# A change to a kernel

A Trainium2 kernel in raw Bass. Each change is traced through the code before it is run; then its result is given, and at the end why.

## The inputs

From the reference program:

~~~python
kernel_name = 'mk_flamingo_gated_d1_seqx_r4_180e52'
~~~

The reference program's inputs, by name, type and shape:

~~~text
x: float32 [8, 512, 256]
ctx_768: float32 [8, 512, 192]
g_xattn: float32 [1]
g_ffn: float32 [1]
L0_xattn_Wq: float32 [256, 256]
L0_xattn_Wk: float32 [256, 192]
L0_xattn_Wv: float32 [256, 192]
L0_xattn_Wo: float32 [256, 256]
L0_xattn_bo: float32 [256]
L0_ffn_router_ln_scale: float32 [256]
L0_ffn_router_ln_bias: float32 [256]
L0_ffn_router_w: float32 [8, 256]
L0_ffn_router_b: float32 [8]
L0_ffn_expert_ln_scale: float32 [8, 256]
L0_ffn_expert_ln_bias: float32 [8, 256]
L0_ffn_w1: float32 [8, 1024, 256]
L0_ffn_b1: float32 [8, 1024]
L0_ffn_w2: float32 [8, 256, 1024]
L0_ffn_b2: float32 [8, 256]
~~~

## The kernel

This version passes the check below. Parts that the changes do not touch are left out, as marked.

~~~python
from contextlib import ExitStack
import concourse.bass as bass
from concourse import mybir
ALU = mybir.AluOpType
ACT = mybir.ActivationFunctionType
AX = mybir.AxisListType
F32 = mybir.dt.float32
F16 = mybir.dt.float16
I32 = mybir.dt.int32
P = 128
W_SCALE = 64.0
LN_EPS, LN2_EPS = 1e-5, 1e-6
FAR_BELOW = -3.0e38
# ... lines 14 to 16 left out
def build(nc, x, ctxT, g_xattn, g_ffn, WqT, WkT, WvT, WoT, bo, rls, rlb, rwT, rb, els, elb, w1T, b1, w2T, b2, out):
    B, S, D = x.shape
    DKV = ctxT.shape[1]
    E, _, H = w1T.shape
    HEADS, HD = 4, D // 4
    T = B * S
    NT_TOK = S // P
    DC = D // P
    KVP = DKV // 2
    HC = H // P
    NT = (2 * T) // TILE + E - 1
    REGION = T + TILE
# ... lines 29 to 40 left out
    def bc(ap1, n):
        return ap1.rearrange("(a d) -> a d", a=1).to_broadcast([n, ap1.shape[0]])
    with ExitStack() as stack:
        def sb(name, shape, dt=F32):
            return stack.enter_context(nc.sbuf_tensor(name, shape, dt))
# ... lines 46 to 51 left out
        def take(n_bytes, dt=F32):
            at = used[0]
            used[0] += n_bytes
            assert used[0] <= E * HC * D * 4
            v = arena[:, at // 4:(at + n_bytes) // 4]
# ... lines 57 to 106 left out
        before = sb("before", [P, P], F16)
# ... lines 108 to 112 left out
        rbias = sb("rbias", [P, E])
# ... lines 114 to 120 left out
        code = sb("code", [P, NT_TOK, E])
        code_i = sb("code_i", [P, NT_TOK, E], I32)
        region_i, region_f = sb("region_i", [P, E], I32), sb("region_f", [P, E])
        base = sb("base", [P, E])
        tok_i, tok_f = sb("tok_i", [P, T // P], I32), sb("tok_f", [P, T // P])
        pad_i = sb("pad_i", [P, 2], I32)
        pad_rows = sb("pad_rows", [P, 2, ROW])
        logit, logit2 = sb("logit", [P, NT_TOK, E]), sb("logit2", [P, NT_TOK, E])
        hot1, hot2 = sb("hot1", [P, NT_TOK, E]), sb("hot2", [P, NT_TOK, E])
        hot16 = sb("hot16", [P, NT_TOK, E], F16)
        tmp8 = sb("tmp8", [P, NT_TOK, E])
        top = sb("top", [P, 8, NT_TOK])
        place = sb("place", [P, NT_TOK, E])
        slot_f, slot_i = sb("slot_f", [P, 2, NT_TOK]), sb("slot_i", [P, 2, NT_TOK], I32)
        tile_i, tile_f = sb("tile_i", [P, NT], I32), sb("tile_f", [P, NT])
        cnt_i, cnt_f = sb("cnt_i", [P, E], I32), sb("cnt_f", [P, E])
        cum, one8 = sb("cum", [P, E]), sb("one8", [P, E])
        past, past_n = sb("past", [P, NT, E]), sb("past_n", [P, NT, E])
        tab = sb("tab", [P, 4, NT])
        tile_expert, tile_row = sb("tile_expert", [P, NT], I32), sb("tile_row", [P, NT], I32)
        pad_at = sb("pad_at", [P, E], I32)
        psum = stack.enter_context(nc.psum_tensor("psum", [P, 8, 512], F32))
        bank_s = [psum[:, i, :] for i in (0, 1)]
        bank_t = [psum[:, i, :] for i in (2, 3)]
        bank_o = [psum[:, i, :] for i in (4, 5)]
        bank_m = [psum[:, i, :] for i in (6, 7)]
        bank_h = [psum[:, i, :] for i in (0, 1, 2, 3)]
        bank_y = [psum[:, i, :] for i in (4, 5)]
        bank_z = psum[:, 6, :]
        small_in = sem("small_in")
        wqkvo_in = [sem(f"wqkvo_in{i}") for i in range(2)]
        x_loaded, ctx_loaded, xres_loaded = sem("x_loaded"), sem("ctx_loaded"), sem("xres_loaded")
        stage_in = [sem(f"stage_in{i}") for i in range(2)]
        const_pool, const_dve = sem("const_pool"), sem("const_dve")
        gates_done, gates_tanh, rbias_mm, rbias_done = sem("gates_done"), sem("gates_tanh"), sem("rbias_mm"), sem("rbias_done")
        wqkvo_hi, wqkvo_lo = sem("wqkvo_hi"), sem("wqkvo_lo")
        ln_stats, ln_done, ln_step = sem("ln_stats"), sem("ln_done"), sem("ln_step")
        ctx_hi_done, ctx_lo_done = sem("ctx_hi_done"), sem("ctx_lo_done")
        res_ready = sem("res_ready")
        side_mm, side_hi, side_done = sem("side_mm"), sem("side_hi"), sem("side_done")
        turned_hi, turned_copied, turned_lo = sem("turned_hi"), sem("turned_copied"), sem("turned_lo")
        score_mm, max_done, exp_done = sem("score_mm"), sem("max_done"), sem("exp_done")
        pT_mm, pT_hi_done, pT_lo_done, pv_mm = sem("pT_mm"), sem("pT_hi_done"), sem("pT_lo_done"), sem("pv_mm")
        on_done, q_placed, k_placed = sem("on_done"), sem("q_placed"), sem("k_placed")
        x_scale_ready, z_scale_ready = sem("x_scale_ready"), sem("z_scale_ready")
        x2_stored = sem("x2_stored")
        z_stats = sem("z_stats")
        z_done, z_step = sem("z_done"), sem("z_step")
        dve, chain = sem("dve"), sem("chain")
        masked, gap_sub, inv_done, gate_step = sem("masked"), sem("gap_sub"), sem("inv_done"), sem("gate_step")
        x_bn, z_bn = sem("x_bn"), sem("z_bn")
        gap_done, gap_exp = sem("gap_done"), sem("gap_exp")
        rows_ready, rows_sent = sem("rows_ready"), sem("rows_sent")
        stage_scaled, stage_hi, stage_lo = sem("stage_scaled"), sem("stage_hi"), sem("stage_lo")
        w2_hi_done, w2_lo_done = sem("w2_hi_done"), sem("w2_lo_done")
        pads_ready, pads_sent, tables = sem("pads_ready"), sem("pads_sent"), sem("tables")
        rows_in = [sem(f"rows_in{i}") for i in range(2)]
        zT_mm, z_aff_done, z_hi_done, z_lo_done = sem("zT_mm"), sem("z_aff_done"), sem("z_hi_done"), sem("z_lo_done")
        h_mm, gelu_done, h_hi_done, h_lo_done = sem("h_mm"), sem("gelu_done"), sem("h_hi_done"), sem("h_lo_done")
        y_mm, y_done, y_added = sem("y_mm"), sem("y_done"), sem("y_added")
        out_stored = sem("out_stored")
# ... lines 182 to 189 stand in the diff
        class Step:
            def __init__(self, name, bank, n, k, hi, bank_before, needs):
                self.name, self.unit, self.bank, self.n, self.k, self.hi = name, UNIT_OF[name], bank, n, k, hi
                self.kind, self.half = name.rstrip("01"), int(name[-1]) if name[-1].isdigit() else 0
                self.bank_before, self.needs = bank_before, needs
        def numbered(names, n0, turned0, own0, hi0):
            steps, turned, own, hi, at = [], turned0, own0, hi0, {}
            for i, name in enumerate(names):
                is_turned = name.rstrip("01") in TURNED
                before = steps[i - 2] if i > 1 else None
                bank_before = (before.kind in TURNED, before.k + 1) if before else (False, own0 - 1 + i)
                at[name] = (is_turned, (turned if is_turned else own) + 1)
                steps.append(Step(name, i % 2, n0 + i, turned if is_turned else own, hi, bank_before, at.get(NEEDS.get(name))))
                turned += is_turned
                own += not is_turned
                hi += name.rstrip("01") in ("oT", "q", "k", "v")
            return steps
        FIRST = numbered(PRE, 0, 0, 0, 0)
        LAST = numbered(POST, 16 * B - 8, 4 * B - 2, 12 * B - 6, 8 * B - 2)
        def steps_of(b):
            if isinstance(b, int) and b == 0:
                return numbered(PRE, 8, 2, 6, 6)
            names = POST if isinstance(b, int) and b == B - 1 else BOTH
            return numbered(names, b * 16, b * 4, b * 12, b * 8 + 4)
        def wait(eng, s, n):
            if not isinstance(n, int) or n > 0:
                eng.wait_ge(s, n)
        def settle(eng):
            eng.sem_inc(settled, 1)
        def over_batches(eng, body):
            body(0, 0)
            with eng.Fori(0, (B - 2) // 2) as i:
                body(i * 2 + 1, 1)
                body(i * 2 + 2, 0)
            body(B - 1, (B - 1) % 2)
        def over_tiles(eng, body):
            body(0, 0)
            with eng.Fori(0, (NT - 3) // 2) as i:
                body(i * 2 + 1, 1)
                body(i * 2 + 2, 0)
        PIECES = E * DC
        PIECE_BYTES = E * HC * D * 4 // PIECES
        AFTER_PRE, AFTER_EVEN = BEFORE_QKV // PIECE_BYTES, EARLY // PIECE_BYTES
        assert B % 2 == 0 and PIECES == 2 * B
        W1_UNITS = {False: (5, 13), True: (0, 1)}
        W2_FIRST_UNIT = 5
        def w2_piece(n, low):
            at = (n // 2) * 2 * HC * D + low * HC * D + (n % 2) * H
            return arena16[:, at:at + H]
        SMALL_LOADS = 11
        Q_DMAS, K_DMAS = 16 * 4, 16 * 8
        block = stack.enter_context(nc.Block())
        @block.sync
        def _(sp):
            sp.dma_start(x_in, x_v[0]).then_inc(x_loaded, 16)
            sp.dma_start(ctx_in[0:KVP], ctx_v[0]).then_inc(ctx_loaded, 16)
            sp.dma_start(stage[0][:, 0:512].rearrange("p (c n) -> p c n", c=DC), WqT.rearrange("(c p) n -> p c n", p=P)).then_inc(wqkvo_in[0], 16)
# ... lines 247 to 252 left out
            sp.dma_start(rbias[:, :], bc(rb, P)).then_inc(small_in, 16)
# ... lines 254 to 264 left out
            def batch(b, par):
                if not (isinstance(b, int) and b == B - 1):
# ... lines 267 to 281 left out
                final = isinstance(b, int) and b == B - 1
# ... lines 283 to 296 left out
                if not final:
                    place(steps_of(b), "k", 1 - par)
                    place(steps_of(b), "q", 1 - par)
# ... lines 300 to 305 left out
            def place(steps, kind, par):
# ... lines 307 to 309 left out
                for dst, placed, rows in where:
                    for row, src in zip(rows, (two_hi[kind], two_lo[kind])):
                        for i in range(2):
                            sp.dma_start(dst[par][row:row + HD, i:HEADS:2, :], src[i * HD:(i + 1) * HD, :, :]).then_inc(placed, 16)
# ... lines 314 to 317 left out
            place(FIRST, "k", 0)
            place(FIRST, "q", 0)
# ... lines 320 to 322 left out
            store_x2(B - 1)
# ... lines 324 to 326 left out
            for e in range(E):
                at = sp.value_load(pad_at[0:1, e:e + 1], min_val=e * REGION, max_val=e * REGION + T)
                sp.dma_start(rows_dram[bass.ds(at, TILE), :].rearrange("(s p) n -> p s n", p=P), pad_rows[:, :, :]).then_inc(pads_sent, 16)
            sp.wait_ge(tables, 2)
            sp.wait_ge(pads_sent, 16 * (2 + E))
            sp.wait_ge(rows_sent, 16 * 2 * NT_TOK * B)
            def load_rows(j, par):
                at = sp.value_load(tile_row[0:1, j:j + 1] if isinstance(j, int) else tile_row[0:1, bass.ds(j, 1)], min_val=0, max_val=E * REGION)
                sp.dma_start(rows_r[par][:, :, :], rows_dram[bass.ds(at, TILE), :].rearrange("(s p) n -> p s n", p=P)).then_inc(rows_in[par], 16)
# ... lines 336 to 343 left out
            sp.wait_ge(x2_stored, 16 * B)
# ... lines 345 to 348 left out
        def _(pool):
# ... lines 350 to 354 left out
            pool.iota(code_i[:, :, :], pattern=[[0, NT_TOK], [-1, E]], base=E, channel_multiplier=0).then_inc(const_pool, 1)
            pool.iota(region_i[:, :], pattern=[[REGION, E]], base=0, channel_multiplier=0).then_inc(const_pool, 1)
            pool.iota(tok_i[:, :], pattern=[[P, T // P]], base=0, channel_multiplier=1).then_inc(const_pool, 1)
            pool.iota(tile_i[:, :], pattern=[[1, NT]], base=0, channel_multiplier=0).then_inc(const_pool, 1)
            pool.iota(pad_i[:, :], pattern=[[P, 2]], base=T, channel_multiplier=1).then_inc(const_pool, 1)
            pool.wait_ge(const_pool, 10)
            pool.affine_select(out=ident[:, :], in_=ident[:, :], compare_op=ALU.not_equal, fill=1.0, base=0,
                               pattern=[[-1, P]], channel_multiplier=1).then_inc(const_pool, 1)
            pool.affine_select(out=before[:, :], in_=before[:, :], compare_op=ALU.is_gt, fill=0.0, base=0,
# ... lines 364 to 369 left out
            def scale_of_x(b):
                pool.wait_ge(ln_stats, b + 1)
                settle(pool)
                pool.tensor_tensor(rs[:, 8, :], mv[:, 0, :, 0], minus[:, :], ALU.mult)
                link(ln_step, b * 2 + 1, pool.tensor_scalar(rs[:, 0, :], mv[:, 0, :, 1], LN_EPS, None, ALU.add))
                link(ln_step, b * 2 + 2, pool.tensor_tensor(rs[:, 1, :], rs[:, 0, :], half[:, :], ALU.pow))
                pool.tensor_tensor(rs[:, 9, :], rs[:, 8, :], rs[:, 1, :], ALU.mult).then_inc(x_scale_ready, 1)
# ... lines 377 to 379 left out
            def residual(b):
                pool.wait_ge(xres_loaded, 16 * (b + 1))
                pool.tensor_tensor(x2, x2, tanh_bo[:, :].unsqueeze(1).to_broadcast([P, NT_TOK, D]), ALU.add).then_inc(res_ready, 1)
            def scale_of_z(b):
# ... lines 384 to 387 left out
                pool.tensor_tensor(rs[:, 10, :], mv[:, 1, :, 0], minus[:, :], ALU.mult)
                link(z_step, c + 1, pool.tensor_scalar(rs[:, 2, :], var, LN_EPS, None, ALU.add))
                link(z_step, c + 2, pool.tensor_tensor(rs[:, 3, :], rs[:, 2, :], half[:, :], ALU.pow))
                link(z_step, c + 3, pool.tensor_tensor(rs[:, 4, :], rs[:, 3, :], rs[:, 3, :], ALU.mult))
                link(z_step, c + 4, pool.tensor_tensor(rs[:, 5, :], rs[:, 4, :], var, ALU.mult))
                link(z_step, c + 5, pool.tensor_scalar(rs[:, 5, :], rs[:, 5, :], LN2_EPS, None, ALU.add))
                link(z_step, c + 6, pool.tensor_tensor(rs[:, 6, :], rs[:, 5, :], half[:, :], ALU.pow))
                link(z_step, c + 7, pool.tensor_tensor(rs[:, 7, :], rs[:, 3, :], rs[:, 6, :], ALU.mult))
                pool.tensor_tensor(rs[:, 11, :], rs[:, 10, :], rs[:, 7, :], ALU.mult).then_inc(z_scale_ready, 1)
# ... lines 397 to 420 left out
            def batch(b, par):
                first, final = isinstance(b, int) and b == 0, isinstance(b, int) and b == B - 1
# ... lines 423 to 428 left out
                if not first:
# ... lines 430 to 435 left out
                if not first:
# ... lines 437 to 439 left out
                if not first:
                    scatter(b - 1)
            over_batches(pool, batch)
            scale_of_z(B - 1)
# ... lines 444 to 446 left out
            scatter(B - 1)
            pool.wait_ge(x2_stored, 16 * B)
            def add_rows(j, par):
# ... lines 450 to 453 left out
                for s in range(2):
                    pool.indirect_dma_start(acc_dram[:, :], bass.IndirectOffsetOnAxis(ap=y_idx[par][:, s:s + 1], axis=0),
                                            y_out[par][:, s, :], None, compute_op=ALU.add).then_inc(y_added, 16)
# ... lines 457 to 462 left out
        def _(act):
# ... lines 464 to 471 left out
            def side(step, b, par):
                if step.kind in ("out", "logits", "prefix"):
                    return
                act.wait_ge(side_mm, step.n + 1)
                c, src = step.half, bank_m[step.bank]
                if step.kind in TURNED:
                    act.activation({"xT": xT_hi, "zT": zrT_hi}[step.kind][:, c, :], src, ACT.Copy).then_inc(turned_hi, 1)
                    wait(act, turned_lo, step.k - 1)
                    act.activation(turned[step.half], src, ACT.Copy).then_inc(turned_copied, 1)
                elif step.kind == "oT":
                    act.activation(oT_hi[:, c, :], src, ACT.Copy).then_inc(side_hi, 1)
                elif step.kind == "v":
                    act.activation(v_hi[par][:, 2 * c:2 * c + 2, :].rearrange("p j d -> p (j d)"), src, ACT.Copy, scale=1.0 / W_SCALE).then_inc(side_hi, 1)
                else:
                    if not (isinstance(b, int) and b == 0):
                        act.wait_ge(*((q_placed, Q_DMAS * b) if step.kind == "q" else (k_placed, K_DMAS * b)))
                    act.activation(two_hi[step.kind][:, c, :], src, ACT.Copy, scale=(QSCALE if step.kind == "q" else 1.0) / W_SCALE).then_inc(side_hi, 1)
            def normalise_x(b):
                act.wait_ge(x_scale_ready, b + 1)
                for j in range(NT_TOK):
                    last = act.activation(xn[:, j, :], x_in[:, j, :], ACT.Identity, bias=rs[:, 9, j:j + 1], scale=rs[:, 1, j:j + 1])
                last.then_inc(ln_done, 1)
            def normalise_z(b):
                act.wait_ge(z_scale_ready, b + 1)
                for j in range(NT_TOK):
                    last = act.activation(rows_w[:, j, 0:D], x2[:, j, :], ACT.Identity, bias=rs[:, 11, j:j + 1], scale=rs[:, 7, j:j + 1])
                last.then_inc(z_done, 1)
            def w2_high(n):
                if n == 0:
                    act.wait_ge(ln_done, B)
                    act.wait_ge(ctx_lo_done, B)
                    act.wait_ge(side_mm, 16 * (B - 1))
                elif n == AFTER_PRE:
                    act.wait_ge(pv_mm, (B - 1) * UNITS)
                elif n == AFTER_EVEN:
                    act.wait_ge(pv_mm, B * UNITS)
                act.wait_ge(stage_in[n % 2], 16 * (PIECES // 2 + n // 2 + 1))
                act.activation(w2_piece(n, 0), stage[n % 2][:, :], ACT.Copy, scale=W_SCALE).then_inc(w2_hi_done, 1)
            def exponentials(b, u):
                g, t, j = b * UNITS + u, u % 2, u // HEADS
                act.wait_ge(max_done, g + 1)
                wait(act, pT_mm, g - 1)
                if u % HEADS == 0:
                    wait(act, on_done, b * NT_TOK + j - 1)
                act.activation(prob[t], bank_s[t], ACT.Exp, bias=neg_max[:, t:t + 1],
                               accum_out=p_sum[:, j % 2, u % HEADS:u % HEADS + 1]).then_inc(exp_done, 1)
            def batch(b, par):
                first, final = isinstance(b, int) and b == 0, isinstance(b, int) and b == B - 1
                for u in range(UNITS):
                    g, t = b * UNITS + u, u % 2
                    if u < UNITS - 1:
                        exponentials(b, u + 1)
                    elif not final:
                        exponentials(b + 1, 0)
                    act.wait_ge(pT_mm, g + 1)
                    wait(act, pv_mm, g - 1)
                    act.activation(pT_hi[t], bank_t[t], ACT.Copy).then_inc(pT_hi_done, 1)
                    for step in steps_of(b):
                        if int(step.unit) == u:
                            side(step, b - 1 if step.name in POST else b + 1, 1 - par)
                    if u == 0 and not final:
                        ctx_high(b + 1)
                    if u == 6 and not final:
                        normalise_x(b + 1)
                    if u == 9 and not first:
                        normalise_z(b - 1)
                    if u in W1_UNITS[final]:
                        s = W1_UNITS[final].index(u)
                        n = b * 2 + s
                        act.wait_ge(stage_in[s], b * 16 + 16)
                        act.activation(stage[s][:, :], stage[s][:, :], ACT.Copy, scale=W_SCALE).then_inc(stage_scaled, 1)
                        act.wait_ge(stage_scaled, n + 1)
                        act.activation(w1_hi[:, n * H:(n + 1) * H] if isinstance(n, int) else w1_hi[:, bass.ds(n * H, H)],
                                       stage[s][:, :], ACT.Copy).then_inc(stage_hi, 1)
                    if final and 0 <= u - W2_FIRST_UNIT < AFTER_EVEN:
                        w2_high(u - W2_FIRST_UNIT)
                    if u == 14 and not first:
                        gap(b - 1)
            def gap(b):
                act.wait_ge(gap_done, b + 1)
                act.activation(top[:, 5, :], top[:, 4, :], ACT.Exp).then_inc(gap_exp, 1)
            ctx_high(0)
            normalise_x(0)
            for step in FIRST:
                side(step, 0, 0)
            exponentials(0, 0)
            over_batches(act, batch)
            for step in LAST:
                if step.name == "zT0":
                    normalise_z(B - 1)
                side(step, B - 1, (B - 1) % 2)
                if step.name in ("oT1", "zT1"):
                    for n in range(2):
                        w2_high(AFTER_EVEN + n + (0 if step.name == "oT1" else 2))
            gap(B - 1)
            for n in range(AFTER_EVEN + 4, PIECES):
                w2_high(n)
            act.wait_ge(tables, 2)
            def rows_high(j):
                act.wait_ge(z_aff_done, j + 1)
                act.activation(z_hi[:, :, :], z_aff[:, :, :], ACT.Copy).then_inc(z_hi_done, 1)
            def gelus(j):
                e = act.value_load(tile_expert[0:1, j:j + 1] if isinstance(j, int) else tile_expert[0:1, bass.ds(j, 1)], min_val=0, max_val=E - 1)
                for m in range(HC // 2):
                    act.wait_ge(h_mm, j * 4 + m + 1)
                    wait(act, h_lo_done, (j - 1) * 4 + m + 1)
                    for i in range(2):
                        hc = 2 * m + i
                        last = act.activation(hid[:, m, i * TILE:(i + 1) * TILE], bank_h[m][:, i * TILE:(i + 1) * TILE], ACT.Gelu,
                                              bias=b1_s[:, bass.ds(e * HC + hc, 1)], scale=1.0 / W_SCALE)
                    last.then_inc(gelu_done, 1)
            rows_high(0)
            gelus(0)
            rows_high(1)
            def tile(j):
                gelus(j + 1)
                rows_high(j + 2)
            with act.Fori(0, NT - 2) as i:
                tile(i)
            gelus(NT - 1)
        @block.tensor
        def _(pe):
            def products(dst, pairs, start=True, stop=True):
                for i, (a, b_) in enumerate(pairs):
                    last = pe.matmul(dst, a, b_, start=start and i == 0, stop=stop and i == len(pairs) - 1)
# ... lines 597 to 599 left out
            def side(step, b, par):
                dst, c, kind = bank_m[step.bank], step.half, step.kind
# ... lines 602 to 606 left out
                if kind in ("xT", "oT", "zT"):
                    if kind == "xT":
                        pe.wait_ge(ln_done, b + 1)
                        src = xn
                    elif kind == "oT":
                        pe.wait_ge(on_done, (b + 1) * NT_TOK)
                        src = o_n[par]
                    else:
                        pe.wait_ge(z_done, b + 1)
                        src = rows_w
                    for j in range(NT_TOK):
                        last = pe.transpose(dst[:, j * P:(j + 1) * P], src[:, j, c * P:(c + 1) * P], ident[:, :])
                elif kind in ("q", "k"):
                    if step.name == "k0":
# ... lines 621 to 644 left out
                elif kind == "logits":
# ... lines 646 to 695 left out
            def batch(b, par):
                first, final = isinstance(b, int) and b == 0, isinstance(b, int) and b == B - 1
                for u in range(UNITS):
# ... lines 699 to 704 left out
                    for step in steps_of(b):
                        if step.unit == u:
# ... lines 707 to 709 left out
                    elif not first:
                        weigh(g - 1, UNITS - 1, 1 - par, b - 1)
                    for step in steps_of(b):
                        if step.unit == u + 0.5:
                            side(step, b - 1 if step.name in POST else b + 1, 1 - par)
            over_batches(pe, batch)
            weigh(B * UNITS - 1, UNITS - 1, (B - 1) % 2, B - 1)
            for st in LAST:
                side(st, B - 1, (B - 1) % 2)
# ... lines 719 to 727 left out
            def hidden(j, e):
                pe.wait_ge(z_lo_done, j + 1)
                for m in range(HC // 2):
                    wait(pe, gelu_done, (j - 1) * 4 + m + 1)
                    for i in range(2):
                        pairs = []
                        for c in range(DC):
                            at = e * (DC * H) + c * H + (2 * m + i) * P
                            pairs += three(w1_hi[:, bass.ds(at, P)], w1_lo[:, bass.ds(at, P)], z_hi[:, c, :], z_lo[:, c, :])
# ... lines 737 to 751 left out
            pe.wait_ge(side_done, 12 * B)
# ... lines 753 to 762 left out
            hidden(NT - 1, expert_of(NT - 1))
            back(NT - 2, expert_of(NT - 2), (NT - 2) % 2)
            back(NT - 1, expert_of(NT - 1), (NT - 1) % 2)
        @block.vector
        def _(v):
            v.memset(ones[:, :], 1.0).then_inc(dve, 1)
            v.memset(one8[:, :], 1.0).then_inc(dve, 1)
            v.wait_ge(const_pool, 10)
            v.tensor_copy(code[:, :, :], code_i[:, :, :]).then_inc(dve, 1)
            v.tensor_copy(region_f[:, :], region_i[:, :]).then_inc(dve, 1)
            v.tensor_copy(base[:, :], region_i[:, :]).then_inc(dve, 1)
            v.tensor_copy(tok_f[:, :], tok_i[:, :]).then_inc(dve, 1)
            v.tensor_copy(tile_f[:, :], tile_i[:, :]).then_inc(dve, 1)
            v.tensor_copy(pad_rows[:, :, D + COL_TOKEN], pad_i[:, :]).then_inc(pads_ready, 1)
            v.wait_ge(small_in, 16 * SMALL_LOADS)
            for k in range(DC):
                v.tensor_copy(rlb_bc[:, k, :], rlb_s[:, k:k + 1].to_broadcast([P, P])).then_inc(dve, 1)
                v.tensor_scalar(rw_sc[:, k, :], rw_raw[:, k, :], rls_s[:, k:k + 1], W_SCALE, ALU.mult, ALU.mult).then_inc(dve, 1)
            v.wait_ge(dve, 11)
            v.tensor_copy(rw_hi[:, :, :], rw_sc[:, :, :]).then_inc(dve, 1)
            v.wait_ge(dve, 12)
            v.tensor_tensor(rw_lo[:, :, :], rw_sc[:, :, :], rw_hi[:, :, :], ALU.subtract).then_inc(const_dve, 1)
            v.wait_ge(gates_tanh, 2)
            v.tensor_scalar(gxw[:, :], gx[:, :], 1.0 / W_SCALE, None, ALU.mult).then_inc(dve, 1)
            v.tensor_scalar(tanh_bo[:, :], tanh_bo[:, :], gx[:, 0:1], None, ALU.mult).then_inc(gates_done, 1)
            def x_stats(b, j):
                if j == 0:
                    v.wait_ge(x_loaded, 16 * (b + 1))
                    wait(v, ln_done, b)
                v.bn_stats(stats[:, 0, j, :], x_in[:, j, :]).then_inc(x_bn, 1)
                if j == NT_TOK - 1:
                    v.wait_ge(x_bn, (b + 1) * NT_TOK)
                    settle(v)
                    for i in range(NT_TOK):
                        last = v.bn_aggr(mv[:, 0, i, :], stats[:, 0, i, :])
                    last.then_inc(ln_stats, 1)
            def z_statistics(b, n):
                v.wait_ge(side_done, n)
                for j in range(NT_TOK):
                    last = v.bn_stats(stats[:, 1, j, :], x2[:, j, :])
                last.then_inc(z_bn, 1)
                v.wait_ge(z_bn, b + 1)
                settle(v)
                for j in range(NT_TOK):
                    last = v.bn_aggr(mv[:, 1, j, :], stats[:, 1, j, :])
                last.then_inc(z_stats, 1)
            v.wait_ge(dve, 13)
            for j in range(NT_TOK):
                x_stats(0, j)
            for i, (hi, lo, src) in enumerate([
                    (wq_hi, wq_lo, stage[0][:, 0:512]), (wo_hi, wo_lo, stage[0][:, 512:1024]),
                    (wk_hi, wk_lo, stage[1][0:KVP, 0:512]), (wv_hi, wv_lo, stage[1][0:KVP, 512:1024])]):
                v.wait_ge(wqkvo_in[i // 2], 32)
                v.tensor_scalar(hi[:, :, :].rearrange("p c n -> p (c n)"), src, W_SCALE, None, ALU.mult).then_inc(wqkvo_hi, 1)
                v.wait_ge(wqkvo_hi, i + 1)
                v.scalar_tensor_tensor(out=lo[:, :, :].rearrange("p c n -> p (c n)"), in0=src, scalar=W_SCALE,
                                       in1=hi[:, :, :].rearrange("p c n -> p (c n)"), op0=ALU.mult, op1=ALU.subtract).then_inc(wqkvo_lo, 1)
# ... lines 820 to 853 stand in the diff
                chained(c + 2, v.reciprocal(top[:, 6, :], top[:, 6, :]))
                chained(c + 3, v.tensor_scalar(top[:, 6, :], top[:, 6, :], gf[:, 0:1], None, ALU.mult))
                chained(c + 4, v.tensor_tensor(rows_w[:, :, D + COL_G2], top[:, 6, :], top[:, 5, :], ALU.mult))
# ... lines 857 to 879 stand in the diff
                    half_of = x2[:, 2 * c:2 * c + 2, :].rearrange("p j d -> p (j d)")
                    v.scalar_tensor_tensor(out=half_of, in0=src, scalar=gxw[:, 0:1], in1=half_of, op0=ALU.mult, op1=ALU.add).then_inc(side_done, 1)
                    return
                v.wait_ge(side_hi, step.hi + 1)
                if kind == "oT":
                    v.tensor_tensor(oT_lo[:, c, :], src, oT_hi[:, c, :], ALU.subtract).then_inc(side_done, 1)
                elif kind == "v":
                    h, l = (t[par][:, 2 * c:2 * c + 2, :].rearrange("p j d -> p (j d)") for t in (v_hi, v_lo))
                    v.scalar_tensor_tensor(out=l, in0=src, scalar=1.0 / W_SCALE, in1=h, op0=ALU.mult, op1=ALU.subtract).then_inc(side_done, 1)
                else:
                    v.scalar_tensor_tensor(out=two_lo[kind][:, c, :], in0=src, scalar=(QSCALE if kind == "q" else 1.0) / W_SCALE, in1=two_hi[kind][:, c, :],
                                           op0=ALU.mult, op1=ALU.subtract).then_inc(side_done, 1)
            for st in FIRST:
                side(st, 0, 0)
            def batch(b, par):
                first, final = isinstance(b, int) and b == 0, isinstance(b, int) and b == B - 1
                for u in range(UNITS):
# ... lines 897 to 902 stand in the diff
                        normalise(b, u // HEADS - 1, par)
                    elif u == 0 and not first:
                        normalise(b - 1, NT_TOK - 1, 1 - par)
                    if final and 0 <= u - W2_FIRST_UNIT < AFTER_EVEN:
# ... lines 907 to 917 stand in the diff
                                       op0=ALU.mult, op1=ALU.subtract).then_inc(w2_lo_done, 1)
            def row_max(g, t):
                v.wait_ge(score_mm, g + 1)
                wait(v, exp_done, g - 1)
                v.tensor_reduce(neg_max[:, t:t + 1], bank_s[t], AX.X, ALU.max, negate=True).then_inc(max_done, 1)
            def normalise(b, j, par):
                n = b * NT_TOK + j
                v.wait_ge(pv_mm, (n + 1) * HEADS)
                wait(v, on_done, n)
                v.reciprocal(p_inv[:, :], p_sum[:, j % 2, :]).then_inc(inv_done, 1)
                v.wait_ge(inv_done, n + 1)
                v.tensor_tensor(o_n[par][:, j, :].rearrange("p (h d) -> p h d", h=HEADS),
                                bank_o[j % 2][:, 0:D].rearrange("p (h d) -> p h d", h=HEADS),
                                p_inv[:, :].unsqueeze(2).to_broadcast([P, HEADS, HD]), ALU.mult).then_inc(on_done, 1)
            row_max(0, 0)
            row_max(1, 1)
            over_batches(v, batch)
            normalise(B - 1, NT_TOK - 1, (B - 1) % 2)
            for step in LAST:
                side(step, B - 1, (B - 1) % 2)
                if step.name == "out1":
                    z_statistics(B - 1, step.k + 1)
# ... lines 940 to 947 stand in the diff
            v.tensor_copy(pad_at[:, :], base[:, :]).then_inc(tables, 1)
            chained(next(links), v.tensor_tensor(cnt_f[:, :], base[:, :], region_f[:, :], ALU.subtract))
            chained(next(links), v.tensor_scalar(cnt_i[:, :], cnt_f[:, :], float(TILE - 1), None, ALU.add))
            chained(next(links), v.tensor_scalar(cnt_i[:, :], cnt_i[:, :], TILE.bit_length() - 1, None, ALU.arith_shift_right))
            chained(next(links), v.tensor_copy(cnt_f[:, :], cnt_i[:, :]))
            chained(next(links), v.tensor_tensor_scan(cum[:, :], one8[:, :], cnt_f[:, :], 0.0, ALU.mult, ALU.add))
            shape = [P, NT, E]
            chained(next(links), v.tensor_tensor(past[:, :, :], tile_f[:, :].unsqueeze(2).to_broadcast(shape),
                                                 cum[:, :].unsqueeze(1).to_broadcast(shape), ALU.is_ge))
            chained(next(links), v.tensor_tensor(past_n[:, :, :], past[:, :, :], cnt_f[:, :].unsqueeze(1).to_broadcast(shape), ALU.mult))
            chained(next(links), v.tensor_reduce(tab[:, 0, :], past[:, :, :], AX.X, ALU.add))
            chained(next(links), v.tensor_reduce(tab[:, 1, :], past_n[:, :, :], AX.X, ALU.add))
            chained(next(links), v.tensor_tensor(tab[:, 1, :], tile_f[:, :], tab[:, 1, :], ALU.subtract))
            chained(next(links), v.tensor_scalar(tab[:, 2, :], tab[:, 0, :], float(E), float(TILE), ALU.is_lt, ALU.mult))
            chained(next(links), v.tensor_tensor(tab[:, 1, :], tab[:, 1, :], tab[:, 2, :], ALU.mult))
            chained(next(links), v.tensor_scalar(tile_expert[:, :], tab[:, 0, :], float(E - 1), None, ALU.min))
            v.scalar_tensor_tensor(out=tile_row[:, :], in0=tab[:, 0, :], scalar=float(REGION), in1=tab[:, 1, :],
                                   op0=ALU.mult, op1=ALU.add).then_inc(tables, 1)
            v.wait_ge(tables, 2)
            for n in range(AFTER_EVEN + 4, PIECES):
                w2_low(n)
            def expert_of(j):
                return v.value_load(tile_expert[0:1, j:j + 1] if isinstance(j, int) else tile_expert[0:1, bass.ds(j, 1)], min_val=0, max_val=E - 1)
            def rows_split(j, par, e):
                v.wait_ge(zT_mm, j + 1)
                wait(v, z_hi_done, j)
                for c in range(DC):
                    col = bass.ds(e * DC + c, 1)
                    last = v.tensor_scalar(z_aff[:, c, :], bank_z[:, c * TILE:(c + 1) * TILE], els_s[:, col], elb_s[:, col], ALU.mult, ALU.add)
                last.then_inc(z_aff_done, 1)
                v.tensor_copy(extras[:, j if isinstance(j, int) else bass.ds(j, 1), :, :] if isinstance(j, int) else
                              extras[:, bass.ds(j, 1), :, :].rearrange("p a s n -> p (a s) n"), rows_r[par][:, :, D:ROW])
                v.wait_ge(z_hi_done, j + 1)
                v.tensor_tensor(z_lo[:, :, :], z_aff[:, :, :], z_hi[:, :, :], ALU.subtract).then_inc(z_lo_done, 1)
            def split_hidden(j, par):
                wait(v, y_mm, j - 1)
                for m in range(HC // 2):
                    cols = slice(m * 2 * TILE, (m + 1) * 2 * TILE)
                    v.wait_ge(gelu_done, j * 4 + m + 1)
                    v.tensor_copy(h_hi[par][:, cols], hid[:, m, :]).then_inc(h_hi_done, 1)
                    v.wait_ge(h_hi_done, j * 4 + m + 1)
                    v.tensor_tensor(h_lo[par][:, cols], hid[:, m, :], h_hi[par][:, cols], ALU.subtract).then_inc(h_lo_done, 1)
            def finish_rows(j, par, e):
                mine = extras[:, j, :, :] if isinstance(j, int) else extras[:, bass.ds(j, 1), :, :].rearrange("p a s n -> p (a s) n")
                wait(v, y_added, 32 * (j - 1))
                wait(v, y_done, j)
                v.tensor_copy(y_idx[par][:, :], mine[:, :, COL_TOKEN])
                v.scalar_tensor_tensor(out=gate[:, :], in0=mine[:, :, COL_E1], scalar=code[:, 0, bass.ds(e, 1)], in1=mine[:, :, COL_DG],
                                       op0=ALU.is_equal, op1=ALU.mult).then_inc(gate_step, 1)
                v.wait_ge(gate_step, j * 3 + 1)
                v.tensor_tensor(gate[:, :], gate[:, :], mine[:, :, COL_G2], ALU.add).then_inc(gate_step, 1)
                v.wait_ge(y_mm, j + 1)
                v.scalar_tensor_tensor(out=y_out[par][:, :, :], in0=bank_y[par][:, :].rearrange("p (s d) -> p s d", s=2), scalar=1.0 / W_SCALE,
                                       in1=b2_all[:, bass.ds(e, 1), :].to_broadcast([P, 2, D]), op0=ALU.mult, op1=ALU.add).then_inc(gate_step, 1)
                v.wait_ge(gate_step, j * 3 + 3)
                for s in range(2):
                    last = v.tensor_scalar(y_out[par][:, s, :], y_out[par][:, s, :], gate[:, s:s + 1], None, ALU.mult)
# ... lines 1005 to 1017 left out
def kernel(**inputs):
# ... lines 1019 to 1023 left out
    E = a("L0_ffn_w1").shape[0]
# ... lines 1025 to 1047 left out
    for name, value in arrays.items():
        value = np.ascontiguousarray(value)
        maps[f"in_{name}"] = value
        args.append(nc.dram_tensor(f"in_{name}", value.shape, mybir.dt.from_np(value.dtype), kind="ExternalInput").ap())
# ... lines 1052 to 1055 left out
~~~

## The check

Each version is built for the chip and then run in the instruction-level simulator with its race detector on. The run must end, and the outputs must be finite and agree with the reference within bounds. A version can fail by a data race, a semaphore race, a deadlock, NaN or inf, wrong values, a read of memory that it has not written, or a refusal by the build. The simulator fills memory that was never written with NaN and refuses most reads of bytes that still belong to an earlier tile.

## Change 1, to the kernel above

~~~diff
--- before.py
+++ after.py
@@ -182,8 +182,8 @@
         settled = sem("settled")
         PRE = ["xT0", "xT1", "k0", "k1", "q0", "q1", "v0", "v1"]
         POST = ["oT0", "oT1", "out0", "out1", "zT0", "zT1", "logits", "prefix"]
-        UNIT_OF = {"oT0": 1, "oT1": 2, "out0": 3, "out1": 4, "xT0": 7, "xT1": 7.5, "k0": 8, "k1": 9, "q0": 10,
-                   "q1": 11, "zT0": 11.5, "zT1": 12, "v0": 12.5, "logits": 13, "v1": 14, "prefix": 15}
+        UNIT_OF = {"oT0": 1, "oT1": 2, "out0": 3, "out1": 4, "xT0": 7, "xT1": 7.5, "k0": 8, "k1": 9, "zT0": 9.5, "q0": 10,
+                   "zT1": 10.5, "q1": 11, "logits": 12, "v0": 12.5, "v1": 13, "prefix": 14.5}
         BOTH = list(UNIT_OF)
         NEEDS = {"q0": "xT1", "logits": "zT1", "out0": "oT1"}
         TURNED = ("xT", "zT")
@@ -820,34 +820,35 @@
             v.wait_ge(rbias_mm, 1)
             v.tensor_tensor(rbias[:, :], bank_s[0][:, 0:E], rbias[:, :], ALU.add).then_inc(rbias_done, 1)
             CHAIN = 19
+            OF_TOKENS = [P, NT_TOK, E]
             def chained(c, ins):
                 ins.then_inc(chain, 1)
                 v.wait_ge(chain, c)
-            def route(b, step):
-                c = b * CHAIN
+            def argmax(c, k):
+                src, hot = ((logit, hot1), (logit2, hot2))[k]
+                chained(c + 1, v.tensor_reduce(top[:, 2 * k, :], src[:, :, :], AX.X, ALU.max))
+                chained(c + 2, v.tensor_tensor(tmp8[:, :, :], src[:, :, :], top[:, 2 * k, :].unsqueeze(2).to_broadcast(OF_TOKENS), ALU.is_equal))
+                chained(c + 3, v.tensor_tensor(tmp8[:, :, :], tmp8[:, :, :], code[:, :, :], ALU.mult))
+                chained(c + 4, v.tensor_reduce(top[:, 2 * k + 1, :], tmp8[:, :, :], AX.X, ALU.max))
+                chained(c + 5, v.tensor_tensor(hot[:, :, :], code[:, :, :], top[:, 2 * k + 1, :].unsqueeze(2).to_broadcast(OF_TOKENS), ALU.is_equal))
+            def logits_and_first(b, step):
                 v.wait_ge(side_mm, step.n + 1)
-                shape = [P, NT_TOK, E]
                 v.scalar_tensor_tensor(out=logit[:, :, :], in0=bank_m[step.bank][:, 0:NT_TOK * E].rearrange("p (j e) -> p j e", j=NT_TOK),
-                                       scalar=1.0 / W_SCALE, in1=rbias[:, :].unsqueeze(1).to_broadcast(shape),
+                                       scalar=1.0 / W_SCALE, in1=rbias[:, :].unsqueeze(1).to_broadcast(OF_TOKENS),
                                        op0=ALU.mult, op1=ALU.add).then_inc(side_done, 1)
                 v.wait_ge(side_done, step.k + 1)
-                for k, (src, hot) in enumerate([(logit, hot1), (logit2, hot2)]):
-                    at = c + k * 5
-                    chained(at + 1, v.tensor_reduce(top[:, 2 * k, :], src[:, :, :], AX.X, ALU.max))
-                    chained(at + 2, v.tensor_tensor(tmp8[:, :, :], src[:, :, :], top[:, 2 * k, :].unsqueeze(2).to_broadcast(shape), ALU.is_equal))
-                    chained(at + 3, v.tensor_tensor(tmp8[:, :, :], tmp8[:, :, :], code[:, :, :], ALU.mult))
-                    chained(at + 4, v.tensor_reduce(top[:, 2 * k + 1, :], tmp8[:, :, :], AX.X, ALU.max))
-                    chained(at + 5, v.tensor_tensor(hot[:, :, :], code[:, :, :], top[:, 2 * k + 1, :].unsqueeze(2).to_broadcast(shape), ALU.is_equal))
-                    if k == 0:
-                        v.scalar_tensor_tensor(out=logit2[:, :, :], in0=hot1[:, :, :], scalar=FAR_BELOW, in1=logit[:, :, :],
-                                               op0=ALU.mult, op1=ALU.add).then_inc(masked, 1)
-                        v.wait_ge(masked, b + 1)
+                argmax(b * CHAIN, 0)
+            def second(b):
+                v.scalar_tensor_tensor(out=logit2[:, :, :], in0=hot1[:, :, :], scalar=FAR_BELOW, in1=logit[:, :, :],
+                                       op0=ALU.mult, op1=ALU.add).then_inc(masked, 1)
+                v.wait_ge(masked, b + 1)
+                argmax(b * CHAIN + 5, 1)
+            def both(b):
                 v.tensor_tensor(top[:, 4, :], top[:, 2, :], top[:, 0, :], ALU.subtract).then_inc(gap_sub, 1)
                 v.wait_ge(gap_sub, b + 1)
                 v.tensor_tensor(hot16[:, :, :], hot1[:, :, :], hot2[:, :, :], ALU.add).then_inc(gap_done, 1)
-            def slots(b, step):
+            def gates(b):
                 c = b * CHAIN + 10
-                shape = [P, NT_TOK, E]
                 v.wait_ge(z_done, b + 1)
                 v.wait_ge(gap_exp, b + 1)
                 chained(c + 1, v.tensor_scalar(top[:, 6, :], top[:, 5, :], 1.0, None, ALU.add))
@@ -857,23 +858,27 @@
                 v.tensor_tensor(rows_w[:, :, D + COL_DG], top[:, 6, :], rows_w[:, :, D + COL_G2], ALU.subtract)
                 v.tensor_copy(rows_w[:, :, D + COL_E1], top[:, 1, :])
                 v.tensor_copy(rows_w[:, :, D + COL_TOKEN], tok_f[:, b * NT_TOK:(b + 1) * NT_TOK] if isinstance(b, int) else tok_f[:, bass.ds(b * NT_TOK, NT_TOK)])
+            def places(b, step):
+                c = b * CHAIN + 14
                 v.wait_ge(side_mm, step.n + 1)
-                chained(c + 5, v.tensor_tensor(place[:, :, :], bank_m[step.bank][:, 0:NT_TOK * E].rearrange("p (j e) -> p j e", j=NT_TOK),
-                                               base[:, :].unsqueeze(1).to_broadcast(shape), ALU.add))
+                chained(c + 1, v.tensor_tensor(place[:, :, :], bank_m[step.bank][:, 0:NT_TOK * E].rearrange("p (j e) -> p j e", j=NT_TOK),
+                                               base[:, :].unsqueeze(1).to_broadcast(OF_TOKENS), ALU.add))
                 v.tensor_tensor(base[:, :], bank_m[step.bank][:, NT_TOK * E:(NT_TOK + 1) * E], base[:, :], ALU.add).then_inc(side_done, 1)
-                chained(c + 6, v.tensor_tensor(tmp8[:, :, :], hot1[:, :, :], place[:, :, :], ALU.mult))
-                chained(c + 7, v.tensor_reduce(slot_f[:, 0, :], tmp8[:, :, :], AX.X, ALU.add))
-                chained(c + 8, v.tensor_tensor(tmp8[:, :, :], hot2[:, :, :], place[:, :, :], ALU.mult))
-                chained(c + 9, v.tensor_reduce(slot_f[:, 1, :], tmp8[:, :, :], AX.X, ALU.add))
+                chained(c + 2, v.tensor_tensor(tmp8[:, :, :], hot1[:, :, :], place[:, :, :], ALU.mult))
+                chained(c + 3, v.tensor_reduce(slot_f[:, 0, :], tmp8[:, :, :], AX.X, ALU.add))
+            def slots(b):
+                c = b * CHAIN + 17
+                chained(c + 1, v.tensor_tensor(tmp8[:, :, :], hot2[:, :, :], place[:, :, :], ALU.mult))
+                chained(c + 2, v.tensor_reduce(slot_f[:, 1, :], tmp8[:, :, :], AX.X, ALU.add))
                 v.tensor_copy(slot_i[:, :, :], slot_f[:, :, :]).then_inc(rows_ready, 1)
             def side(step, b, par):
                 src, c, kind = bank_m[step.bank], step.half, step.kind
                 if kind in TURNED:
                     return
                 if kind == "logits":
-                    return route(b, step)
+                    return logits_and_first(b, step)
                 if kind == "prefix":
-                    return slots(b, step)
+                    return places(b, step)
                 if kind == "out":
                     v.wait_ge(side_mm, step.n + 1)
                     v.wait_ge(res_ready, b + 1)
@@ -897,6 +902,10 @@
                     g, t = b * UNITS + u, u % 2
                     if not (final and u >= UNITS - 2):
                         row_max(g + 2, t)
+                    if u == 13 and not first:
+                        second(b - 1)
+                    if u == 15 and not first:
+                        gates(b - 1)
                     v.wait_ge(pT_hi_done, g + 1)
                     v.tensor_tensor(pT_lo[t], bank_t[t], pT_hi[t], ALU.subtract).then_inc(pT_lo_done, 1)
                     if u % HEADS == 0 and u > 0:
@@ -907,11 +916,15 @@
                         w2_low(u - W2_FIRST_UNIT)
                     if u < NT_TOK and not final:
                         x_stats(b + 1, u)
+                    if u == 13 and not first:
+                        both(b - 1)
                     if u == 5 and not first:
                         z_statistics(b - 1, [step.k for step in steps_of(b) if step.name == "out1"][0] + 1)
                     for step in steps_of(b):
-                        if int(step.unit) == u:
+                        if int(step.unit + (step.name == "prefix")) == u:
                             side(step, b - 1 if step.name in POST else b + 1, 1 - par)
+                    if u == 15 and not first:
+                        slots(b - 1)
             def w2_low(n):
                 v.wait_ge(w2_hi_done, n + 1)
                 v.scalar_tensor_tensor(out=w2_piece(n, 1), in0=stage[n % 2][:, :], scalar=W_SCALE, in1=w2_piece(n, 0),
@@ -940,8 +953,12 @@
                     w2_low(AFTER_EVEN)
                     w2_low(AFTER_EVEN + 1)
                 if step.name == "logits":
+                    second(B - 1)
+                    both(B - 1)
                     w2_low(AFTER_EVEN + 2)
                     w2_low(AFTER_EVEN + 3)
+                    gates(B - 1)
+            slots(B - 1)
             t0 = B * CHAIN
             links = iter(range(t0 + 1, t0 + 100))
             v.wait_ge(side_done, 12 * B)
~~~

### Trace

1. Hunks in order.
 - `UNIT_OF`: zT0 goes from 11.5 to 9.5, zT1 from 12 to 10.5, logits from 13 to 12, v1 from 14 to 13, prefix from 15 to 14.5. `BOTH = list(UNIT_OF)` changes order too, so step numbers, banks 6/7 (`bank_m`) and the `side_mm`, `side_done` and `turned_*` counts are touched.
 - `route` is split into `argmax`, `logits_and_first`, `second` and `both`: `logit`, `logit2`, `hot1`, `hot2`, `tmp8`, `top`, `hot16`; `chain`, `masked`, `gap_sub`, `gap_done`.
 - `slots` is split into `gates`, `places` and `slots`: `rows_w`, `place`, `base`, `slot_f`, `slot_i`; `chain`, `rows_ready`.
 - Vector `side` dispatch: logits and prefix.
 - Vector `batch`: `second` and `gates` placed after `row_max`, at units 13 and 15.
 - Vector `batch`: `both` at 13, prefix dispatched at `int(step.unit + 1)`, `slots` at the end of 15.
 - Vector tail: `second`, `both` and `gates` after logits, `slots` after the loop.

2. Numbering of `BOTH`. New order: oT0 0, oT1 1, out0 2, out1 3, xT0 4, xT1 5, k0 6, k1 7, zT0 8, q0 9, zT1 10, q1 11, logits 12, v0 13, v1 14, prefix 15. `turned` counts: xT0 0, xT1 1, zT0 2, zT1 3, as before. `own` counts: oT 0 and 1, out 2 and 3, k 4 and 5, q 6 and 7, logits 8, v 9 and 10, prefix 11, total 12. `hi`: oT 0 and 1, k 2 and 3, q 4 and 5, v 6 and 7. The totals 16, 4, 12 and 8 match the multipliers in `steps_of`. `NEEDS` entries q0 to xT1 and logits to zT1 are still defined before use. Closed by `at[name] = ...` running in list order.

3. Batch 0 uses `numbered(PRE, 8, 2, 6, 6)`. Its order is xT0, xT1, k0, k1, q0, q1, v0, v1, at units 7, 7.5, 8, 9, 10, 11, 12.5, 13. Units are non-decreasing, so the tensor engine issues steps 8 to 15 in numeric order. Does v1 at 13 overwrite `v_hi[1]` while it is being read? On the tensor engine the only reader of the other parity would be `weigh(g - 1, UNITS - 1, 1 - par, b - 1)` at unit 0 of a non-first batch, so batch 0 has none there. No POST step exists in batch 0, and `not first` keeps `second`, `both`, `gates` and `slots` out. Batch 0 completes as far as printed lines show, leaving `side_mm` at 16.

4. Batch 1 on the tensor engine. The POST steps serve batch 0. zT0 has n = 16 + 8 = 24 and is issued in the half slot of unit 9 by `if step.unit == u + 0.5: side(step, b - 1 ...)`. Inside `side`, kind zT takes `pe.wait_ge(z_done, b + 1)` with b = 0, so it needs `z_done` at 1. Its sources are the rows in `rows_w`.

5. Who raises `z_done`? Only `normalise_z` on the scalar engine: `last.then_inc(z_done, 1)`. In the scalar `batch` it sits at `if u == 9 and not first: normalise_z(b - 1)`, a line the diff leaves alone. It stands after the loop `for step in steps_of(b): if int(step.unit) == u: side(step, ...)` in the same unit.

6. Question: does zT0 now fall in that loop before `normalise_z`? `int(9.5)` is 9. At u = 9 the scalar loop runs `side` for k1 (unit 9) and then for zT0 (unit 9.5). zT0 is not among `("out", "logits", "prefix")`, so it reaches `act.wait_ge(side_mm, step.n + 1)`, that is `side_mm >= 25`. `normalise_z(0)` comes later in the scalar program. Formerly zT0 had unit 11.5, so its scalar side ran at u = 11, two units after `normalise_z`.

7. Can `side_mm` reach 25 without zT0's transposes? FIRST supplies steps 0 to 7, batch 0 steps 8 to 15, and batch 1 steps 16 to 23 are oT0 to k1, giving 24. The 25th increment belongs to zT0. Later steps such as q0 (unit 10) come behind zT0 in the tensor program, which is stopped at the `z_done` wait. The exact `side_mm` increment line is left out, but the printed step handlers that wait for it wait for `step.n + 1`, which fixes one per step. So 25 cannot arrive first.

8. Does any other engine break the cycle? Pool supplies `z_scale_ready`, and vector supplies `z_stats` at unit 5; neither raises `z_done`. The scalar queue is strict FIFO, as the PSUM page of the Trainium skill states, and here the wait stands in the engine's own program, so `normalise_z` cannot overtake it. The cycle is: scalar waits for `side_mm` 25, tensor waits for `z_done` 1, scalar issues that increment only after its wait.

9. Does it depend on loop form? For the `Fori` body b is symbolic: `steps_of(b)` returns `BOTH` and `first` is False, so the first trip has it. Batch B-1 uses `POST`, where zT0 still has unit 9.5, with the same order. The tail is different: `if step.name == "zT0": normalise_z(B - 1)` stands before `side`, so it would be sound, but it is never reached.

10. Vector hunks, briefly. `chain` counts per batch: `argmax(b * CHAIN, 0)` gives 1 to 5, the second 6 to 10, gates 11 to 14 (c = 10), places 15 to 17 (c = 14), slots 18 and 19 (c = 17). This is contiguous and ends at CHAIN = 19. In the batch the order is logits at 12, `second` and `both` at 13, `gates` at 15, prefix at 15, `slots` last, matching those counts. `tmp8` reuse is separated by `chained` waits.

11. Prefix at 14.5 on the tensor side needs `hot16`, whose `gap_done` increment is in `both` at vector unit 13. `gates` at vector unit 15 precedes `pT_hi_done` and waits for `gap_exp`, issued by scalar `gap(b - 1)` at unit 14 after `gap_done`; scalar reaches it without needing vector unit 15. The tensor wait lines for prefix are left out. No cycle shows there.

12. Could a race come earlier? In batch 1 before unit 9, the printed order of oT, out, xT, k0 and the unit work is what it was, and the bank sequence for those positions is unchanged. In batch 0 only v1 moved, closed in step 3. Nothing earlier than the unit 9 stall is found.

13. Weighing: the single fault is certain on every schedule. In batch 1, unit 9, the scalar engine should stop on `side_mm >= 25` with `normalise_z(0)` still behind it, while the tensor engine stops on `z_done >= 1`. Pool and vector then run dry. The forecast is a deadlock.

Verdict before the run: it deadlocks (chance of passing: 2 in 100).

### Result

The version deadlocked.

~~~text
DeadlockException: Deadlock detected!
simulate(): machine quiescent with 19 timeline(s) still parked — deadlock:
  core 0 I-1390: parked on SemWait { wait: SyncWait { sync_type: semaphore, id: 122, ant_name: Some("side_mm"), wait_mode: sem_ge_reg, wait_value: None, wait_reg: Some("Activation_tmp_1342") }, receive_overhead_ns: 8 }
  core 0 I-170: parked on SemWait { wait: SyncWait { sync_type: semaphore, id: 142, ant_name: Some("z_done"), wait_mode: sem_ge_reg, wait_value: None, wait_reg: Some("SP_tmp_140") }, receive_overhead_ns: 0 }
  core 0 I-2986: parked on SemWait { wait: SyncWait { sync_type: semaphore, id: 142, ant_name: Some("z_done"), wait_mode: sem_ge_reg, wait_value: None, wait_reg: Some("PE_tmp_2645") }, receive_overhead_ns: 29 }
[cut]
~~~

## Trying a fix

Steps 4 to 7 found this fault. The printed entry for `side_mm`, register `Activation_tmp_1342`, is the scalar wait of step 6; `z_done` with `PE_tmp_2645` is the tensor wait of step 4. `SP_tmp_140` shows the sync engine also waiting for `z_done`. The list is cut after three of 19, without values.

~~~diff
--- before.py
+++ after.py
@@ -529,4 +529,6 @@
                     for step in steps_of(b):
                         if int(step.unit) == u:
+                            if step.name == "zT0":
+                                normalise_z(b - 1)
                             side(step, b - 1 if step.name in POST else b + 1, 1 - par)
                     if u == 0 and not final:
@@ -534,6 +536,4 @@
                     if u == 6 and not final:
                         normalise_x(b + 1)
-                    if u == 9 and not first:
-                        normalise_z(b - 1)
                     if u in W1_UNITS[final]:
                         s = W1_UNITS[final].index(u)
~~~

`normalise_z(b - 1)` now precedes zT0's `side_mm` wait, as in the scalar tail, and k1 still comes first. Batch 0 has no zT0; every later batch has one, so `z_done` still rises once per batch. The `z_stats` work is at vector unit 5, so nothing printed closes a new cycle. What remains is the left-out Pool order and tensor waits, and a fault of the split router that the deadlock hid. The printed counts agree, so a pass is likely. Chance of passing: 88 in 100.

The patched version passed the check.

The run confirms that issuing `normalise_z(b - 1)` just before zT0's `side` ends the deadlock and that the simulator finds no second fault; the patched version was not run on a chip. It cures the fault: the increment of `z_done` now precedes the wait that depends on it. It keeps every new unit and adds no wait. The same call placed before the step loop of unit 9 is another place the printed order allows, but no printed run tested it.

## Why change 1 failed

The rule is from the code: a wait stops the increments that follow it in the same engine's program. Before the change zT0 at unit 11.5 was dispatched by the scalar engine at unit 11, so the fixed call at unit 9 had already been issued. The Trainium skill's page on debugging hangs names unsatisfiable semaphore waits as a usual cause of a hang. Neither of these two waits can ever be met, so a chip should hang too (not run).

The trace in hindsight. The forecast of a deadlock was right, and steps 5 to 7 decided it. Step 13 counted only Pool and vector among the engines left behind; the message adds one on SP. Step 7 rested on one `side_mm` increment per step, whose line is left out; the parked waits agree with it. The patched version settles step 2's renumbering, step 10's `chain` counts and step 11's left-out prefix waits as far as the simulator goes.

To carry over. When a table of units moves a step earlier, recompute for each engine where its dispatch rule (`int(step.unit)` or the half slot) puts the step, and check that the producer of its input, placed by a separate fixed `if u == ...`, still comes before that engine's wait on the step.
